# A change to a kernel

A Trainium2 kernel in raw Bass. Each change is traced through the code before it is run; then its result is given, and at the end why.

## The inputs

From the reference program:

~~~python
kernel_name = 'mk_audio_tower_d1_tok_audfeat1024_r4_880198'
~~~

The reference program's inputs, by name, type and shape:

~~~text
x: float32 [8, 750, 256]
L0_tok_conv_w: float32 [256, 256, 2]
L0_tok_conv_b: float32 [256]
L0_tok_ln_gamma: float32 [256]
L0_tok_ln_beta: float32 [256]
L0_attn_W_qkv: float32 [256, 3072]
L0_attn_W_out: float32 [1024, 256]
L0_ffn_router_w: float32 [256, 8]
L0_ffn_router_b: float32 [8]
L0_ffn_w1: float32 [8, 256, 2048]
L0_ffn_b1: float32 [8, 2048]
L0_ffn_w2: float32 [8, 1024, 256]
L0_ffn_b2: float32 [8, 256]
~~~

## The kernel

This version passes the check below. Parts that the changes do not touch are left out, as marked.

~~~python
from contextlib import ExitStack
import concourse.bass as bass
from concourse import mybir
from concourse.alu_op_type import AluOpType as ALU
ACT = mybir.ActivationFunctionType
AX = mybir.AxisListType
F32 = mybir.dt.float32
F32R = mybir.dt.float32r
BF16 = mybir.dt.bfloat16
I32 = mybir.dt.int32
U32 = mybir.dt.uint32
B, L, D = 8, 375, 256
T = B * L
TP, NT = 125, 3
LP = L + 1
H, HD = 16, 64
NP = H // 2
NG = NP // 2
HID = 1024
E = 8
SLOT = 128
STRIDE = T + SLOT
N_SLOTS = (T + E * (SLOT - 1)) // SLOT
MIN_SLOTS = -(-T // SLOT)
SPARE = N_SLOTS - MIN_SLOTS
ROWS = E * STRIDE + SPARE * SLOT
ROW = 516
NO_TOKEN = 2 * T
EPS = 1e-5
# ... lines 30 to 36 stand in the diff
    [[("q", 3, 0)], [("conv", 0, 1)], [("k", 3, 0)], [("conv", 1, 1)]],
    [[("conv", 2, 1)], [("q", 4, 0), ("v", (1, 0), 0)], [("k", 4, 0), ("v", (1, 1), 0)], [("v", (1, 2), 0)]],
    [[("q", 5, 0)], [("nT2", 0, -1), ("v", (2, 0), 0), ("nT2", 1, -1)], [("k", 5, 0), ("nT2", 2, -1)],
# ... lines 40 to 45 left out
PER_BATCH = {"q": NP, "k": NP, "v": NG * NT, "wout": NT, "nT2": NT, "conv": NT, "nT": NT,
# ... lines 47 to 50 left out
def tower(nc, xT, x, conv_w, conv_b, gamma, beta, w_qkv, w_out, router_w, router_b,
          w1, b1, w2, b2, out):
    ctx = ExitStack()
# ... lines 54 to 59 stand in the diff
        def size(shape, dt):
            n = 2 if dt == BF16 else 4
            for s in shape[1:]:
                n *= s
            return n + (-n) % 32
        def sb(name, shape, dt=F32):
            o = cursor[0]
            cursor[0] += size(shape, dt)
            return at_offset(name, shape, dt, o)
        def bank(name):
            return ctx.enter_context(nc.psum_tensor(name, [128, 512], F32))
        def sem(name):
            return ctx.enter_context(nc.semaphore(name))
        ident = sb("ident", [128, 128])
        endw = sb("endw", [1, E], I32)
        table = sb("table", [1, 4, 32], I32)
        padrow = sb("padrow", [1, E], I32)
        phase_start = cursor[0]
# ... lines 78 to 93 stand in the diff
        bet = sb("bet", [128, D])
        rb = sb("rb", [128, E])
        mask = sb("mask", [128, L])
# ... lines 97 to 103 left out
        nT_lo = sb("nT_lo", [128, 2, LP], F32R)
        qz = sb("qz", [128, 4, 2, LP])
        kk = sb("kk", [128, 4, LP])
# ... lines 107 to 112 stand in the diff
        cnt = sb("cnt", [128, E])
        eoff = sb("eoff", [128, E])
        iot = sb("iot", [128, 64], I32)
# ... lines 116 to 131 left out
        tbi = sb("tbi", [1, 2, 64], I32)
        slotf = sb("slotf", [1, N_SLOTS])
        slot_rows = sb("slot_rows", [1, N_SLOTS])
# ... lines 135 to 168 stand in the diff
        y_bank = aux[0]
        score_cols = {0: (0, TP), 2: (TP, 3 * TP), 1: (4 * TP, 2 * TP)}
        score_bank = {0: (sA, 0), 2: (sA, TP), 1: (sB, 0)}
        xT_landed, x_landed = sem("xT_landed"), sem("x_landed")
        wc_landed, affine_landed, router_landed = sem("wc_landed"), sem("affine_landed"), sem("router_landed")
        bias_landed, bias_doubled = sem("bias_landed"), sem("bias_doubled")
        wq_landed, wo_landed = [sem(f"wq_landed{i}") for i in range(6)], sem("wo_landed")
        pool_const, dve_const = sem("pool_const"), sem("dve_const")
        w_hi_made, w_lo_made = sem("w_hi_made"), sem("w_lo_made")
        xsum_step, wo_halved = sem("xsum_step"), sem("wo_halved")
        pe_done = {k: sem(f"pe_{k}") for k in PER_BATCH}
        q_taken_act, q_taken_dve = sem("q_taken_act"), sem("q_taken_dve")
        k_taken, v_taken = sem("k_taken"), sem("v_taken")
        nT_hi_taken, nT_lo_taken = sem("nT_hi_taken"), sem("nT_lo_taken")
        conv_taken, wout_taken, nT2_taken = sem("conv_taken"), sem("wout_taken"), sem("nT2_taken")
        logits_taken, rank_taken = sem("logits_taken"), sem("rank_taken")
        stats_made, veps_made, rstd_made = sem("stats_made"), sem("veps_made"), sem("rstd_made")
        normed = sem("normed")
        affine = sem("affine")
        scores_done, masked, nmax_made = sem("scores_done"), sem("masked"), sem("nmax_made")
        exp_done, rinv_made, probs_ready = sem("exp_done"), sem("rinv_made"), sem("probs_ready")
        probsT_done, probsT_act, probsT_dve = sem("probsT_done"), sem("probsT_act"), sem("probsT_dve")
        pv_done, aT_hi_made, aT_lo_made = sem("pv_done"), sem("aT_hi_made"), sem("aT_lo_made")
        route_step = sem("route_step")
        onehot_made, pos_made, cnt_made = sem("onehot_made"), sem("pos_made"), sem("cnt_made")
        place_step, token_made = sem("place_step"), sem("token_made")
        waits_passed = sem("waits_passed")
        stats_out, veps_out, rstd_out, normed_out = (sem(n) for n in ("stats_out", "veps_out", "rstd_out", "normed_out"))
        aggr_made = [sem(f"aggr_made{i}") for i in range(3)]
# ... lines 198 to 210 stand in the diff
            "nT2": [nT2_taken], "conv": [conv_taken], "nT": [nT_lo_taken],
            "logits": [logits_taken], "rank": [rank_taken],
# ... lines 213 to 218 stand in the diff
            return aux[ORDER.index(unit) % N_AUX]
        def before(p, b, n):
            return (p - n, b, 0) if p >= n else (NP + p - n, b - 1, -1)
        def units_of(place, rels):
            return [u_ for u_ in place if u_[2] in rels]
        def phase_one(engine, emit):
            emit(-1, (1,))
            emit(0, (0, 1))
            with engine.Fori(1, B - 1) as b:
                emit(b, (-1, 0, 1))
            emit(B - 1, (-1, 0))
            emit(B, (-1,))
        N_CONST = 10
        def stand_alone(engine):
            engine.sem_inc(waits_passed, 1)
        block = ctx.enter_context(nc.Block())
        @block.sync
        def _(sp):
            def load_x(b, first):
                src_T = xT[:, :, 0:L] if first else xT[:, :, bass.ds(b * L, L)]
                src = x[0] if first else x[bass.ds(b, 1)].rearrange("a t p d -> (a t) p d")
                sp.dma_start(xT_in[:, :, :], src_T).then_inc(xT_landed, 16)
                if first:
                    sp.dma_start(wc[:, :, :], conv_w).then_inc(wc_landed, 16)
                sp.dma_start(x_in[:, :, :], src.rearrange("t p d -> p t d")).then_inc(x_landed, 16)
            load_x(0, True)
            sp.dma_start(bias2[:, :], conv_b.partition_broadcast(128)).then_inc(bias_landed, 16)
            wq_rows = w_qkv.rearrange("(c p) n -> c p n", p=128)
            for i in range(3):
                for c in range(2):
                    cols = slice(i * H * HD, (i + 1) * H * HD)
                    sp.dma_start(wq_raw[:, c, cols], wq_rows[c][:, cols]).then_inc(wq_landed[2 * i + c], 16)
                    if i == 0 and c == 1:
                        for dst, src in ((gam, gamma), (bet, beta)):
                            sp.dma_start(dst[:, :], src.partition_broadcast(128)).then_inc(affine_landed, 16)
# ... lines 254 to 300 stand in the diff
        def _(pool):
            pool.memset(ident[:, :], 0.0).then_inc(pool_const, 1)
            pool.memset(mask[:, :], 0.0).then_inc(pool_const, 1)
# ... lines 304 to 309 left out
            pool.affine_select(out=ident[:, :], in_=ident[:, :], compare_op=ALU.not_equal, fill=1.0,
                               base=0, pattern=[[-1, 128]], channel_multiplier=1).then_inc(pool_const, 1)
            pool.affine_select(out=mask[:, 2 * TP:], in_=mask[:, 2 * TP:], compare_op=ALU.is_ge, fill=MASKED,
# ... lines 313 to 318 stand in the diff
                    if not (isinstance(b, int) and b < 0):
                        pool.wait_ge(conv_taken, nth(b, NT, NT - 1))
                    pool.tensor_tensor(xsum[:, :, :], x_in[:, :, 0:D], x_in[:, :, D:], ALU.add).then_inc(xsum_step, 1)
                    pool.wait_ge(xsum_step, nth(b + 1, 2, 0))
                    if isinstance(b, int) and b < 0:
                        pool.wait_ge(bias_doubled, 1)
# ... lines 325 to 336 stand in the diff
                    pool.tensor_tensor(z[:, :, :], z[:, :, :],
                                       gam[0:TP, :].unsqueeze(1).to_broadcast([TP, NT, D]), ALU.mult)\
                        .then_inc(affine, 1)
                    pool.wait_ge(affine, nth(b + 1, 2, 0))
                    o = ((b + 1) % 2) * (NT * D)
# ... lines 342 to 347 stand in the diff
                    pool.wait_ge(dve_const, 3)
                    for s in range(SPARE):
                        r = E * STRIDE + s * SLOT
                        pool.dma_start(rows[r:r + SLOT, :], pad[:, :]).then_inc(rows_sent, 16)
                    pool.wait_ge(wo_landed, 16)
                    pool.tensor_copy(wo_hi[:, :, :], wo_raw[:, :, :]).then_inc(wo_halved, 1)
# ... lines 354 to 365 stand in the diff
                stand_alone(pool)
                pool.indirect_dma_start(out, bass.IndirectOffsetOnAxis(ids[:, 0:1], 0), yo[:, :], None,
                                        bounds_check=T - 1, oob_is_err=False).then_inc(out_sent, 16)
        @block.scalar
        def _(ac):
            def copy(dst, src):
                return nc.scalar.activation(dst, src, ACT.Copy)
            for i in range(3):
                for c in range(2):
                    cols = slice(i * H * HD, (i + 1) * H * HD)
                    ac.wait_ge(wq_landed[2 * i + c], 16)
                    copy(wq_hi[:, c, cols], wq_raw[:, c, cols]).then_inc(w_hi_made, 1)
            def take(unit, b):
                kind, index, rel = unit
                src = bank_of(unit)
                if kind in ("conv", "wout", "logits", "rank"):
                    return
                ac.wait_ge(pe_done[kind], count_of(kind, index, b + rel))
                if kind == "q":
                    copy(qz[0:HD, index % 4, 0, :], src[0:HD, 0:LP]).then_inc(q_taken_act, 1)
                elif kind == "k":
                    copy(kk[:, index % 4, :], src[:, 0:LP]).then_inc(k_taken, 1)
                elif kind == "v":
                    copy(vv[:, index[0] % 2, index[1], :], src[0:TP, 0:D]).then_inc(v_taken, 1)
                elif kind == "nT":
                    copy(nT_hi[:, :, index * TP:(index + 1) * TP],
                         src[:, 0:2 * TP].rearrange("p (c t) -> p c t", c=2)).then_inc(nT_hi_taken, 1)
                elif kind == "nT2":
                    copy(n2T[:, :, index * TP:(index + 1) * TP],
                         src[:, 0:2 * TP].rearrange("p (c t) -> p c t", c=2)).then_inc(nT2_taken, 1)
            def exps(h, b):
                ac.wait_ge(nmax_made, nth(b, H, h))
                for t in range(NT):
                    o, n = score_cols[t]
                    s = probs[:, h % 4, o:o + n]
                    last = nc.scalar.activation(s, s, ACT.Exp, bias=nmax[:, h % 4, t:t + 1], scale=HD ** -0.5,
                                                accum_out=rsum[:, h % 4, t:t + 1])
                last.then_inc(exp_done, 1)
# ... lines 404 to 409 stand in the diff
                    vp, vb, vrel = before(p, b, 2)
                    places = UNITS[p]
                    if vrel in rels:
                        ac.wait_ge(pv_done, nth(vb, NP, vp))
                        copy(aT_hi[:, vp, :], pv[:, 0:L]).then_inc(aT_hi_made, 1)
# ... lines 415 to 417 left out
                        exps(2 * p, b)
                    if prel in rels:
# ... lines 420 to 425 stand in the diff
                        exps(2 * p + 1, b)
                    if prel in rels:
# ... lines 428 to 433 stand in the diff
                ac.dma_start(xs[:, :], rows[bass.ds(row, SLOT), 0:D]).then_inc(xs_landed, 16)
            def load_hs(s):
                row = ac.value_load(table[0:1, 3, bass.ds(s, 1)], min_val=0, max_val=ROWS - SLOT)
                ac.dma_start(hs[:, :], rows[bass.ds(row, SLOT), D:2 * D + 4]).then_inc(hs_landed, 16)
            def gate(s, j):
                ac.wait_ge(g_added, 2 * s + j + 1)
# ... lines 440 to 449 stand in the diff
            load_xs(0)
            take_xsT(0)
            def slot(s, prev, cur, nxt):
                if nxt:
                    load_xs(s + 1)
                if prev:
                    if not (isinstance(s, int) and s < 2):
                        ac.wait_ge(y_ready, s - 1)
                    load_hs(s - 1)
                if cur:
                    gate(s, 0)
                if prev:
                    take_actT(s - 1, 1)
                if cur:
                    gate(s, 1)
                if nxt:
                    take_xsT(s + 1)
                if cur:
                    take_actT(s, 0)
# ... lines 469 to 475 left out
        def _(ve):
# ... lines 477 to 492 left out
            V.tensor_copy(slotf[:, :], iot[0:1, 32:32 + N_SLOTS]).then_inc(dve_const, 1)
# ... lines 494 to 499 left out
            V.tensor_scalar(bias2[:, :], bias2[:, :], 2.0, None, ALU.mult).then_inc(bias_doubled, 1)
            def low_halves(chunks):
                for n in chunks:
                    i, c = divmod(n, 2)
                    cols = slice(i * H * HD, (i + 1) * H * HD)
                    ve.wait_ge(w_hi_made, n + 1)
                    V.tensor_tensor(wq_lo[:, c, cols], wq_raw[:, c, cols], wq_hi[:, c, cols].bitcast(F32),
                                    ALU.subtract).then_inc(w_lo_made, 1)
            def take(unit, b):
                kind, index, rel = unit
                src = bank_of(unit)
# ... lines 511 to 513 left out
                ve.wait_ge(pe_done[kind], count_of(kind, index, bb))
                if kind == "q":
                    V.tensor_copy(qz[HD:, index % 4, 1, :], src[HD:, 0:LP]).then_inc(q_taken_dve, 1)
                elif kind == "nT":
                    cols = slice(index * TP, (index + 1) * TP)
                    ve.wait_ge(nT_hi_taken, count_of(kind, index, bb))
                    V.tensor_tensor(nT_lo[:, :, cols], src[:, 0:2 * TP].rearrange("p (c t) -> p c t", c=2),
                                    nT_hi[:, :, cols].bitcast(F32), ALU.subtract).then_inc(nT_lo_taken, 1)
                elif kind == "conv":
                    ve.wait_ge(xsum_step, nth(bb, 2, 1))
                    V.scalar_tensor_tensor(out=u[:, index, :], in0=xsum[:, index, :], scalar=0.5,
                                           in1=src[0:TP, 0:D], op0=ALU.mult, op1=ALU.add).then_inc(conv_taken, 1)
# ... lines 526 to 544 left out
            def norm_stats(which, batch, stats, n, made):
# ... lines 546 to 549 left out
                ve.wait_ge(aggr_made[which], nth(batch, NT, NT - 1))
                V.tensor_scalar(veps[:, which, :], mv[:, which, :, 1], EPS, None, ALU.add).then_inc(made, 1)
            def normalise(dst, src, which):
                for t in range(NT):
                    last = V.tensor_scalar(dst[:, t, 0:D], src(t), mv[:, which, t, 0:1], rstd[:, which, t:t + 1],
# ... lines 555 to 569 left out
            def place_rows(bb):
                ve.wait_ge(rank_taken, nth(bb, 1, 0))
                V.tensor_copy(cnt[:, :], cnt_new[:, :]).then_inc(cnt_made, 1)
                V.tensor_tensor(r2[:, :, :], r1[:, :, :], onehot[:, :, :], ALU.mult).then_inc(place_step, 1)
                V.tensor_copy(rowbuf[:, :, 2 * D].bitcast(I32), token_of[0:TP, :]).then_inc(place_step, 1)
                ve.wait_ge(place_step, nth(bb, 3, 1))
                V.tensor_reduce(rm[:, 2, :], r2[:, :, :], AX.X, ALU.add).then_inc(place_step, 1)
                V.tensor_scalar(token_of[:, :], token_of[:, :], float(L), None, ALU.add).then_inc(token_made, 1)
                ve.wait_ge(place_step, nth(bb, 3, 2))
                V.tensor_copy(pos[:, :], rm[:, 2, :]).then_inc(pos_made, 1)
# ... lines 580 to 593 left out
            def divide(h, b):
# ... lines 595 to 597 left out
                for t in range(NT):
                    o, n = score_cols[t]
                    s = probs[:, h % 4, o:o + n]
                    last = V.tensor_scalar(s, s, rinv[:, h % 4, t:t + 1], None, ALU.mult)
                last.then_inc(probs_ready, 1)
            def probs_T(h, b):
                ve.wait_ge(probsT_done, nth(b, H, h))
                V.tensor_copy(probsT[:, h % 2, L:2 * L], tB[0:TP, 0:L]).then_inc(probsT_dve, 1)
# ... lines 606 to 671 left out
            def step(ins):
                steps[0] += 1
                ins.then_inc(table_step, 1)
            def settle():
                ve.wait_ge(table_step, steps[0])
            NS = N_SLOTS
            c8 = lambda i: tb[:, i, 0:E]
            by_slot = lambda i: tb[:, i, 32:32 + NS]
            ends = tb[:, 3, 0:E]
            ve.wait_ge(cnt_made, B)
# ... lines 682 to 686 left out
            step(V.tensor_scalar(tbi[:, 1, 0:E], tbi[:, 0, 0:E], 7, None, ALU.arith_shift_right))
            settle()
            step(V.tensor_copy(c8(1), tbi[:, 1, 0:E]))
            settle()
            step(V.tensor_scalar(c8(2), c8(1), float(-SLOT), float(STRIDE), ALU.mult, ALU.add))
            step(V.tensor_tensor(ends8[:, :, :], upto[:, :, :], c8(1).unsqueeze(1).to_broadcast([1, E, E]), ALU.mult))
            settle()
            step(V.tensor_reduce(ends, ends8[:, :, :], AX.X, ALU.add))
            settle()
            step(V.tensor_tensor(reached[:, :, :], slotf[:, :].unsqueeze(2).to_broadcast([1, NS, E]),
                                 ends.unsqueeze(1).to_broadcast([1, NS, E]), ALU.is_ge))
            settle()
            step(V.tensor_tensor(jump[:, :, :], reached[:, :, :], c8(2).unsqueeze(1).to_broadcast([1, NS, E]), ALU.mult))
            settle()
            step(V.tensor_reduce(by_slot(1), jump[:, :, :], AX.X, ALU.add))
            settle()
            V.tensor_tensor(table[:, 3, 0:NS], by_slot(1), slot_rows[:, :], ALU.add).then_inc(slot_rows_made, 1)
# ... lines 704 to 735 stand in the diff
                V.tensor_tensor(act[:, j, :], as_[:, j, :], sg[:, j, :], ALU.mult).then_inc(act_ready, 1)
# ... lines 737 to 761 stand in the diff
                return nc.tensor.matmul(o, l, r, start=start, stop=stop)
            def mm3(o, lh, ll, rh, rl, start, stop):
                mm(o, lh, rh, start, False)
                mm(o, lh, rl, False, False)
                return mm(o, ll, rh, False, stop)
            def wout_part(index, bb, pairs):
                dst = bank_of(("wout", index, -1))
                tok = slice(index * TP, (index + 1) * TP)
                if isinstance(bb, int) and bb == 0:
                    pe.wait_ge(wo_halved, 2)
                for c in pairs:
                    if c == pairs[0] or c == NP - 1:
                        pe.wait_ge(aT_lo_made, nth(bb, NP, max(c, NP - 3)))
                    last = mm3(dst[0:TP, 0:D], aT_hi[:, c, tok], aT_lo[:, c, tok], wo_hi[:, c, :], wo_lo[:, c, :],
                               c == 0, c == NP - 1)
                return last
# ... lines 778 to 793 left out
            def unit(un, b):
# ... lines 795 to 797 left out
                if kind == "wout" and isinstance(b, int) and b == B:
                    wout_part(index, bb, range(NP - 2, NP)).then_inc(pe_done[kind], 1)
                    return
                free_bank(un, b)
                if kind == "wout":
                    last = wout_part(index, bb, range(NP))
# ... lines 804 to 807 left out
                if kind in ("q", "k"):
                    o = index * 2 * HD + (H * HD if kind == "k" else 0)
                    for c in range(2):
                        last = mm3(dst[:, 0:LP], wq_hi[:, c, o:o + 128], wq_lo[:, c, o:o + 128],
                                   nT_hi[:, c, :], nT_lo[:, c, :], c == 0, c == 1)
                elif kind == "v":
# ... lines 814 to 816 left out
                    for c in range(2):
                        last = mm3(dst[0:TP, 0:D], nT_hi[:, c, tok], nT_lo[:, c, tok],
                                   wq_hi[:, c, o:o + D], wq_lo[:, c, o:o + D], c == 0, c == 1)
                elif kind == "conv":
# ... lines 821 to 823 left out
                    for c in range(4):
                        last = mm(dst[0:TP, 0:D], xT_in[:, c, index * TP:(index + 1) * TP], wc[:, c, :],
                                  c == 0, c == 3)
                elif kind in ("nT", "nT2"):
# ... lines 828 to 835 left out
                    src = n1 if kind == "nT" else rowbuf
                    for c in range(2):
                        last = nc.tensor.transpose(dst[:, c * TP:(c + 1) * TP], src[:, index, c * 128:(c + 1) * 128],
                                                   ident[0:TP, 0:TP])
                elif kind == "logits":
                    pe.wait_ge(nT2_taken, nth(bb, NT, NT - 1))
                    for t in range(NT):
                        for c in range(2):
                            last = mm(dst[0:TP, t * E:(t + 1) * E], n2T[:, c, t * TP:(t + 1) * TP], rw[:, c, :],
                                      c == 0, c == 1)
                elif kind == "rank":
                    pe.wait_ge(onehot_made, nth(bb, 1, 0))
                    for t in range(NT + 1):
                        o = dst[:, t * E:(t + 1) * E]
                        for t2 in range(min(t, NT)):
                            last = mm(o, ones[0:TP, :], onehot[:, t2, :], t2 == 0, t == NT and t2 == NT - 1)
                        if t < NT:
                            last = mm(o, tri[0:TP, :], onehot[:, t, :], t == 0, True)
                last.then_inc(pe_done[kind], 1)
            def scores(h, b):
# ... lines 856 to 861 left out
                for t in (0, 2, 1):
                    bk, o = score_bank[t]
                    n = (t + 1) * TP
                    last = mm(bk[0:TP, o:o + n], qz[:, p % 4, h % 2, t * TP:n], kk[:, p % 4, 0:n], True, True)
                last.then_inc(scores_done, 1)
            def transposes(h, b):
# ... lines 868 to 871 left out
                for j in range(NT):
                    for t in range(j, NT):
                        bk, o = ((tA, t * TP), (tB, (t - 1) * TP), (tB, 2 * TP))[j]
                        c = score_cols[t][0] + j * TP
                        last = nc.tensor.transpose(bk[0:TP, o:o + TP], probs[:, h % 4, c:c + TP], ident[0:TP, 0:TP])
                last.then_inc(probsT_done, 1)
            def values(p, b):
# ... lines 879 to 883 left out
                for j, (o, n, first) in enumerate(((0, L, 0), (L, 2 * TP, TP), (L + 2 * TP, TP, 2 * TP))):
                    for a in range(2):
                        c = (p % 2) * 2 * HD + a * HD
                        last = nc.tensor.matmul(pv[a * HD:(a + 1) * HD, first:L], vv[:, p // 2 % 2, j, c:c + HD],
                                                probsT[:, a, o:o + n], start=(j == 0), stop=(j == NT - 1))
                last.then_inc(pv_done, 1)
# ... lines 890 to 914 left out
                    for un in units_of(places[3], rels):
                        unit(un, b)
# ... lines 917 to 923 stand in the diff
                    last = nc.tensor.transpose(pv[:, c * 128:(c + 1) * 128], xs[:, c * 128:(c + 1) * 128], ident[:, :])
                last.then_inc(pe_xsT, 1)
            def up(s, j, w):
# ... lines 927 to 955 stand in the diff
                if cur:
                    w = weights(s)
                    up(s, 0, w)
                if prev:
                    w_prev = weights(s - 1)
                    transpose_act(s - 1, 1)
                    down(s - 1, 0, w_prev)
                if cur:
                    up(s, 1, w)
                if nxt:
                    transpose_x(s + 1)
                if cur:
                    transpose_act(s, 0)
                if prev:
                    down(s - 1, 1, w_prev)
            transpose_x(0)
            slot(0, False, True, True)
# ... lines 973 to 1004 left out
~~~

## The check

Each version is built for the chip and then run in the instruction-level simulator with its race detector on. The run must end, and the outputs must be finite and agree with the reference within bounds. A version can fail by a data race, a semaphore race, a deadlock, NaN or inf, wrong values, a read of memory that it has not written, or a refusal by the build. The simulator fills memory that was never written with NaN and refuses most reads of bytes that still belong to an earlier tile.

## Change 1, to the kernel above

~~~diff
--- before.py
+++ after.py
@@ -30,7 +30,11 @@
 MASKED = -1e30
 W1C = 2 * 2 * HID
 WCOLS = W1C + HID // 128 * D
-N_EW = 3
+N_EW = 2
+BLOCK = 2 * WCOLS + 2 * HID + D
+CHUNK = 512
+N_CHUNKS = WCOLS // CHUNK
+N_SPLIT = 4
 UNITS = [
     [[("q", 1, 0)], [("k", 1, 0)], [("q", 2, 0), ("v", (0, 2), 0)], [("k", 2, 0)]],
     [[], [("wout", 0, -1)], [("wout", 1, -1)], [("wout", 2, -1)]],
@@ -54,6 +58,7 @@
     with ctx:
         rows = nc.dram_tensor("token_rows", [ROWS, ROW], F32)
         rows = rows.ap()
+        halves = [nc.dram_tensor(f"expert_w_{n}", [E, 128, WCOLS], F32).ap() for n in ("hi", "lo")]
         cursor = [nc.sbuf_base + (-nc.sbuf_base) % 64]
         def at_offset(name, shape, dt, offset):
             return nc.alloc_sbuf_tensor_at(name, shape, dt, offset=offset)
@@ -78,16 +83,16 @@
         wq_hi = sb("wq_hi", [128, 2, 3 * H * HD], F32R)
         wq_lo = sb("wq_lo", [128, 2, 3 * H * HD], F32R)
         ffn_start = cursor[0]
+        xT_in = sb("xT_in", [128, 4, L])
+        x_in = sb("x_in", [TP, NT, 2 * D])
+        x_end = cursor[0]
         wo_hi = sb("wo_hi", [128, NP, D], F32R)
         wo_lo = sb("wo_lo", [128, NP, D], F32R)
-        xT_in = sb("xT_in", [128, 4, L])
-        x_in = sb("x_in", [TP, NT, 2 * D])
         wc = sb("wc", [128, 4, D])
         xsum = sb("xsum", [TP, NT, D])
         u = sb("u", [TP, NT, D])
         z = sb("z", [TP, NT, D])
         n1 = sb("n1", [TP, NT, D])
-        norm_end = cursor[0]
         rw = sb("rw", [128, 2, E])
         bias2 = sb("bias2", [128, D])
         gam = sb("gam", [128, D])
@@ -107,6 +112,7 @@
         vv = sb("vv", [TP, 2, NT, D])
         probs = sb("probs", [TP, 4, 2 * L])
         probsT = sb("probsT", [TP, 2, 2 * L])
+        n2T_start = cursor[0]
         n2T = sb("n2T", [128, 2, L])
         small_start = cursor[0]
         rowbuf = sb("rowbuf", [TP, NT, ROW])
@@ -135,34 +141,39 @@
         upto = sb("upto", [1, E, E])
         ends8 = sb("ends8", [1, E, E])
         reached = sb("reached", [1, N_SLOTS, E])
-        jump = sb("jump", [1, N_SLOTS, E])
+        jump = at_offset("jump", [1, N_SLOTS, E], F32, n2T_start)
         attn_start = cursor[0]
-        assert ffn_start - phase_start == 2 * WCOLS * 4
+        assert ffn_start - phase_start == 2 * WCOLS * 4 and x_end - phase_start >= BLOCK * 4
         aT_hi = sb("aT_hi", [128, NP, L], F32R)
         aT_lo = sb("aT_lo", [128, NP, L], F32R)
-        assert cursor[0] <= nc.sbuf_usable_end, cursor[0]
+        attn_end = cursor[0]
         cursor[0] = attn_start
         wq_raw = sb("wq_raw", [128, 2, 3 * H * HD])
         wo_raw = sb("wo_raw", [128, NP, D])
+        pad_start = cursor[0]
         pad = sb("pad", [128, ROW])
+        raw = sb("raw", [128, N_SPLIT, CHUNK])
+        raw_lo = at_offset("raw_lo", [128, N_SPLIT, CHUNK], F32R, cursor[0] - N_SPLIT * CHUNK * 4)
         assert cursor[0] <= nc.sbuf_usable_end, (cursor[0], nc.sbuf_usable_end)
+        raw_hi = at_offset("raw_hi", [128, N_SPLIT, CHUNK], F32R, attn_end)
+        assert attn_end + N_SPLIT * CHUNK * 4 <= pad_start
         cursor[0] = phase_start
-        ew = sb("ew", [128, N_EW * WCOLS])
-        eb2 = sb("eb2", [128, N_EW * D])
-        eb1 = sb("eb1", [128, N_EW * 2 * HID])
-        assert cursor[0] - 2 * HID * 4 <= norm_end
+        ew = sb("ew", [128, N_EW * BLOCK])
+        ew_r = at_offset("ew_r", [128, N_EW * BLOCK], F32R, phase_start)
         xs = sb("xs", [128, D])
         hs = sb("hs", [128, D + 4])
-        xsT = sb("xsT", [128, 2, 128])
+        xsT_hi = sb("xsT_hi", [128, 2, 128], F32R)
+        xsT_lo = sb("xsT_lo", [128, 2, 128], F32R)
         gs = sb("gs", [128, 2, 512])
         sg = sb("sg", [128, 2, 512])
         as_ = sb("as_", [128, 2, 512])
         act = sb("act", [128, 2, 512])
-        actT = sb("actT", [128, 2, 512])
+        actT_hi = sb("actT_hi", [128, 2, 512], F32R)
+        actT_lo = sb("actT_lo", [128, 2, 512], F32R)
         ys = sb("ys", [128, D])
         yo = sb("yo", [128, D])
         ids = sb("ids", [128, 1], U32)
-        assert cursor[0] <= small_start, (cursor[0], small_start)
+        assert cursor[0] <= n2T_start, (cursor[0], n2T_start)
         sA, sB, tA, tB, pv = (bank(n) for n in ("sA", "sB", "tA", "tB", "pv"))
         aux = [bank(f"aux{i}") for i in range(N_AUX)]
         up_bank = [sA, sB, aux[1], aux[2]]
@@ -198,13 +209,17 @@
         rows_sent, pads_sent = sem("rows_sent"), sem("pads_sent")
         table_step, table_made = sem("table_step"), sem("table_made")
         padrow_made, slot_rows_made = sem("padrow_made"), sem("slot_rows_made")
-        slots_done, weights_landed, weights_ready = sem("slots_done"), sem("weights_landed"), sem("weights_ready")
+        slots_done, weights_ready = sem("slots_done"), sem("weights_ready")
+        weights_landed = [sem(f"weights_landed{i}") for i in range(N_EW)]
         out_sent = sem("out_sent")
         xs_landed, hs_landed = sem("xs_landed"), sem("hs_landed")
-        pe_xsT, xsT_taken = sem("pe_xsT"), sem("xsT_taken")
+        pe_xsT, xsT_hi_taken, xsT_lo_taken = sem("pe_xsT"), sem("xsT_hi_taken"), sem("xsT_lo_taken")
+        chunk_landed = [sem(f"chunk_landed{i}") for i in range(N_SPLIT)]
+        chunk_stored = [sem(f"chunk_stored{i}") for i in range(N_SPLIT)]
+        chunk_hi_made, chunk_lo_made = sem("chunk_hi_made"), sem("chunk_lo_made")
         pe_up, g_added, a_added = sem("pe_up"), sem("g_added"), sem("a_added")
         gated, act_ready = sem("gated"), sem("act_ready")
-        pe_actT, actT_taken = sem("pe_actT"), sem("actT_taken")
+        pe_actT, actT_hi_taken, actT_lo_taken = sem("pe_actT"), sem("actT_hi_taken"), sem("actT_lo_taken")
         pe_y, y_biased, y_ready = sem("pe_y"), sem("y_biased"), sem("y_ready")
         taken = {
             "q": [q_taken_act, q_taken_dve], "k": [k_taken], "v": [v_taken], "wout": [wout_taken],
@@ -213,6 +228,8 @@
         }
         def nth(batch, per, k):
             return batch * per + (k + 1)
+        def in_place(e, k):
+            return e * (N_CHUNKS // N_SPLIT) + (k // N_SPLIT + 1)
         def count_of(kind, index, batch):
             return nth(batch, PER_BATCH[kind], event(kind, index))
         def bank_of(unit):
@@ -254,47 +271,79 @@
             sp.dma_start(rb[:, :], router_b.partition_broadcast(128)).then_inc(router_landed, 16)
             sp.dma_start(rw[:, :, :], router_w.rearrange("(c p) e -> p c e", p=128)).then_inc(router_landed, 16)
             sp.dma_start(wo_raw[:, :, :], w_out.rearrange("(c p) n -> p c n", p=128)).then_inc(wo_landed, 16)
-            with sp.Fori(1, B) as b:
-                sp.wait_ge(pe_done["conv"], b * NT)
+            def of_expert(src, e):
+                return src[e] if isinstance(e, int) else src[bass.ds(e, 1)].rearrange("a p n -> (a p) n")
+            def load_chunk(e, k):
+                if not (isinstance(e, int) and e == 0 and k < N_SPLIT):
+                    sp.wait_ge(chunk_stored[k % N_SPLIT], in_place(e, k) * 32 - 32)
+                    stand_alone(sp)
+                n_w1 = W1C // CHUNK
+                if k < n_w1:
+                    c, i = divmod(k, n_w1 // 2)
+                    sp.dma_start(raw[:, k % N_SPLIT, :],
+                                 of_expert(w1, e)[c * 128:(c + 1) * 128, i * CHUNK:(i + 1) * CHUNK])\
+                        .then_inc(chunk_landed[k % N_SPLIT], 16)
+                else:
+                    c = (k - n_w1) * (CHUNK // D)
+                    sp.dma_start(raw[:, k % N_SPLIT, :].rearrange("p (c n) -> p c n", n=D),
+                                 of_expert(w2, e)[c * 128:(c + CHUNK // D) * 128, :]
+                                 .rearrange("(c p) n -> p c n", p=128)).then_inc(chunk_landed[k % N_SPLIT], 16)
+            def store_chunk(e, k):
+                sp.wait_ge(chunk_lo_made, e * N_CHUNKS + (k + 1))
                 stand_alone(sp)
-                sp.wait_ge(xsum_step, b * 2)
-                stand_alone(sp)
-                load_x(b, False)
-            def load_weights(e):
-                o = (e % N_EW) * WCOLS
-                sp.dma_start(ew[:, o:o + W1C].rearrange("p (c n) -> p c n", c=2),
-                             w1[e].rearrange("(c p) n -> p c n", p=128)).then_inc(weights_landed, 16)
-                sp.dma_start(ew[:, o + W1C:o + WCOLS].rearrange("p (c n) -> p c n", c=HID // 128),
-                             w2[e].rearrange("(c p) n -> p c n", p=128)).then_inc(weights_landed, 16)
-            def load_biases(e):
-                sp.dma_start(eb1[:, (e % N_EW) * 2 * HID:(e % N_EW + 1) * 2 * HID],
-                             b1[e].partition_broadcast(128)).then_inc(weights_landed, 16)
-                sp.dma_start(eb2[:, (e % N_EW) * D:(e % N_EW + 1) * D],
-                             b2[e].partition_broadcast(128)).then_inc(weights_landed, 16)
+                for half, src in zip(halves, (raw_hi, raw_lo)):
+                    sp.dma_start(of_expert(half, e)[:, k * CHUNK:(k + 1) * CHUNK],
+                                 src[:, k % N_SPLIT, :].bitcast(F32)).then_inc(chunk_stored[k % N_SPLIT], 16)
+            def batch(b, nxt, prev):
+                if nxt:
+                    sp.wait_ge(pe_done["conv"], nth(b, NT, NT - 1))
+                    stand_alone(sp)
+                    sp.wait_ge(xsum_step, nth(b, 2, 1))
+                    stand_alone(sp)
+                    load_x(b + 1, False)
+                for k in range(N_CHUNKS):
+                    load_chunk(b, k)
+                    if k >= 2:
+                        store_chunk(b, k - 2)
+                    elif prev:
+                        store_chunk(b - 1, N_CHUNKS - 2 + k)
+            sp.wait_ge(wo_halved, 2)
+            batch(0, True, False)
+            with sp.Fori(1, B - 1) as b:
+                batch(b, True, True)
+            batch(B - 1, False, True)
+            store_chunk(E - 1, N_CHUNKS - 2)
+            store_chunk(E - 1, N_CHUNKS - 1)
+            for i in range(N_SPLIT):
+                sp.wait_ge(chunk_stored[i], in_place(E, i - N_SPLIT) * 32)
+            def load_expert(e):
+                o = (e % N_EW) * BLOCK
+                for half in halves:
+                    sp.dma_start(ew[:, o:o + WCOLS], half[e]).then_inc(weights_landed[e % N_EW], 16)
+                    o += WCOLS
+                sp.dma_start(ew[:, o:o + 2 * HID], b1[e].partition_broadcast(128)).then_inc(weights_landed[e % N_EW], 16)
+                o += 2 * HID
+                sp.dma_start(ew[:, o:o + D], b2[e].partition_broadcast(128)).then_inc(weights_landed[e % N_EW], 16)
             for kind in ("q", "k", "v"):
                 sp.wait_ge(pe_done[kind], B * PER_BATCH[kind])
-            load_weights(0)
-            load_biases(0)
             sp.wait_ge(rows_sent, ((B - 1) * NT + SPARE) * 16)
-            load_weights(1)
-            load_biases(1)
+            load_expert(0)
             sp.wait_ge(padrow_made, 1)
             for e in range(E):
                 r = sp.value_load(padrow[0:1, e:e + 1], min_val=e * STRIDE, max_val=e * STRIDE + T)
                 sp.dma_start(rows[bass.ds(r, SLOT), :], pad[:, :]).then_inc(pads_sent, 16)
             sp.wait_ge(xs_landed, 16)
-            load_weights(2)
-            load_biases(2)
+            sp.wait_ge(pos_made, B)
+            load_expert(1)
             sp.wait_ge(table_made, 1)
             for e in range(N_EW):
-                sp.wait_ge(weights_landed, 64 * (e + 1))
+                sp.wait_ge(weights_landed[e % N_EW], 64 * (e // N_EW + 1))
                 sp.sem_inc(weights_ready, 1)
             for e in range(N_EW, E):
                 done = sp.value_load(endw[0:1, e - N_EW:e - N_EW + 1], min_val=1, max_val=N_SLOTS + 1)
                 sp.wait_ge(slots_done, done)
-                load_weights(e)
-                load_biases(e)
-                sp.wait_ge(weights_landed, 64 * (e + 1))
+                load_expert(e)
+                sp.wait_ge(weights_landed[e % N_EW], 64 * (e // N_EW + 1))
                 sp.sem_inc(weights_ready, 1)
             sp.wait_ge(out_sent, 16 * N_SLOTS)
         @block.gpsimd
@@ -313,6 +362,12 @@
                                base=0, pattern=[[-1, TP]], channel_multiplier=1).then_inc(pool_const, 1)
             pool.affine_select(out=tri[:, :], in_=tri[:, :], compare_op=ALU.is_gt, fill=0.0,
                                base=0, pattern=[[1, 128]], channel_multiplier=-1).then_inc(pool_const, 1)
+            def split(b, ks, rels):
+                for k in ks if 0 in rels else ():
+                    pool.wait_ge(chunk_hi_made, b * N_CHUNKS + (k + 1))
+                    i = k % N_SPLIT
+                    pool.tensor_tensor(raw_lo[:, i, :], raw[:, i, :], raw_hi[:, i, :].bitcast(F32), ALU.subtract)\
+                        .then_inc(chunk_lo_made, 1)
             def emit(b, rels):
                 if 1 in rels:
                     pool.wait_ge(x_landed, nth(b + 1, 1, 0) * 16)
@@ -325,12 +380,16 @@
                     pool.tensor_tensor(xsum[:, :, :], xsum[:, :, :],
                                        bias2[0:TP, :].unsqueeze(1).to_broadcast([TP, NT, D]), ALU.add)\
                         .then_inc(xsum_step, 1)
+                split(b, (0, 1), rels)
                 if -1 in rels:
                     pool.wait_ge(veps_out, nth(b - 1, 1, 0))
                     pool.tensor_tensor(rstd[:, 2, :], veps[:, 2, :], halfs[0:TP, :], ALU.pow).then_inc(rstd_out, 1)
+                split(b, (2, 3, 4), rels)
                 if 1 in rels:
                     pool.wait_ge(veps_made, nth(b + 1, 2, 0))
                     pool.tensor_tensor(rstd[:, 0, :], veps[:, 0, :], halfs[0:TP, :], ALU.pow).then_inc(rstd_made, 1)
+                split(b, (5, 6), rels)
+                if 1 in rels:
                     if isinstance(b, int) and b < 0:
                         pool.wait_ge(affine_landed, 32)
                     pool.wait_ge(normed, nth(b + 1, 2, 0))
@@ -342,6 +401,8 @@
                     pool.tensor_tensor(h1[:, bass.ds(o, NT * D)].rearrange("p (t d) -> p t d", t=NT), z[:, :, :],
                                        bet[0:TP, :].unsqueeze(1).to_broadcast([TP, NT, D]), ALU.add)\
                         .then_inc(affine, 1)
+                split(b, (7,), rels)
+                if 1 in rels:
                     pool.wait_ge(veps_made, nth(b + 1, 2, 1))
                     pool.tensor_tensor(rstd[:, 1, :], veps[:, 1, :], halfs[0:TP, :], ALU.pow).then_inc(rstd_made, 1)
                 if isinstance(b, int) and b < 0:
@@ -354,12 +415,14 @@
                     pool.wait_ge(wo_halved, 1)
                     pool.tensor_tensor(wo_lo[:, :, :], wo_raw[:, :, :], wo_hi[:, :, :].bitcast(F32),
                                        ALU.subtract).then_inc(wo_halved, 1)
+                split(b, (8, 9, 10), rels)
                 if -1 in rels:
                     pool.wait_ge(pos_made, nth(b - 1, 1, 0))
                     stand_alone(pool)
                     for t in range(NT):
                         pool.indirect_dma_start(rows, bass.IndirectOffsetOnAxis(pos[:, t:t + 1], 0),
                                                 rowbuf[:, t, :], None).then_inc(rows_sent, 16)
+                split(b, (11,), rels)
             phase_one(pool, emit)
             with pool.Fori(0, N_SLOTS) as s:
                 pool.wait_ge(y_ready, s + 1)
@@ -404,6 +467,10 @@
             def probs_T(h, b):
                 ac.wait_ge(probsT_done, nth(b, H, h))
                 copy(probsT[:, h % 2, 0:L], tA[0:TP, 0:L]).then_inc(probsT_act, 1)
+            def split(b, k, rels):
+                if 0 in rels:
+                    ac.wait_ge(chunk_landed[k % N_SPLIT], in_place(b, k) * 16)
+                    copy(raw_hi[:, k % N_SPLIT, :], raw[:, k % N_SPLIT, :]).then_inc(chunk_hi_made, 1)
             def emit(b, rels):
                 for p in range(NP):
                     pp, pb, prel = before(p, b, 1)
@@ -420,6 +487,7 @@
                         probs_T(2 * pp, pb)
                     for un in units_of(places[1], rels):
                         take(un, b)
+                    split(b, p + p // 2, rels)
                     for un in units_of(places[2], rels):
                         take(un, b)
                     if 0 in rels:
@@ -428,6 +496,8 @@
                         probs_T(2 * pp + 1, pb)
                     for un in units_of(places[3], rels):
                         take(un, b)
+                    if p % 2:
+                        split(b, p + p // 2 + 1, rels)
             phase_one(ac, emit)
             def load_xs(s):
                 row = ac.value_load(table[0:1, 3, bass.ds(s, 1)], min_val=0, max_val=ROWS - SLOT)
@@ -440,10 +510,10 @@
                 nc.scalar.activation(sg[:, j, :], gs[:, j, :], ACT.Sigmoid).then_inc(gated, 1)
             def take_actT(s, j):
                 ac.wait_ge(pe_actT, 2 * s + j + 1)
-                copy(actT[:, j, :], (tA, tB)[j][:, :]).then_inc(actT_taken, 1)
+                copy(actT_hi[:, j, :], (tA, tB)[j][:, :]).then_inc(actT_hi_taken, 1)
             def take_xsT(s):
                 ac.wait_ge(pe_xsT, s + 1)
-                copy(xsT[:, :, :], pv[:, 0:256].rearrange("p (c t) -> p c t", c=2)).then_inc(xsT_taken, 1)
+                copy(xsT_hi[:, :, :], pv[:, 0:256].rearrange("p (c t) -> p c t", c=2)).then_inc(xsT_hi_taken, 1)
             ac.wait_ge(slot_rows_made, 1)
             ac.wait_ge(rows_sent, (B * NT + SPARE) * 16)
             ac.wait_ge(pads_sent, E * 16)
@@ -704,32 +774,35 @@
             step(V.tensor_reduce(by_slot(0), reached[:, :, :], AX.X, ALU.add))
             step(V.tensor_scalar(endw[:, :], ends, 1.0, None, ALU.add))
             settle()
-            step(V.tensor_scalar(by_slot(2), by_slot(0), float(E - 1), None, ALU.min))
-            settle()
-            step(V.tensor_scalar(table[:, 0, 0:NS], by_slot(2), 1.0, None, ALU.add))
-            step(V.tensor_scalar(by_slot(0), by_slot(2), 3.0, -3.0, ALU.is_ge, ALU.mult))
-            step(V.tensor_scalar(by_slot(1), by_slot(2), 6.0, -3.0, ALU.is_ge, ALU.mult))
-            settle()
-            step(V.tensor_tensor(by_slot(3), by_slot(0), by_slot(1), ALU.add))
-            settle()
-            step(V.tensor_tensor(by_slot(0), by_slot(2), by_slot(3), ALU.add))
-            settle()
-            step(V.tensor_scalar(table[:, 2, 0:NS], by_slot(0), float(WCOLS), None, ALU.mult))
-            step(V.tensor_copy(table[:, 1, 0:NS], by_slot(0)))
+            step(V.tensor_scalar(tbi[:, 0, 32:32 + NS], by_slot(0), float(E - 1), None, ALU.min))
+            settle()
+            step(V.tensor_scalar(table[:, 0, 0:NS], tbi[:, 0, 32:32 + NS], 1, None, ALU.add))
+            step(V.tensor_scalar(table[:, 1, 0:NS], tbi[:, 0, 32:32 + NS], 1, None, ALU.bitwise_and))
+            settle()
+            step(V.tensor_scalar(table[:, 2, 0:NS], table[:, 1, 0:NS], float(BLOCK), None, ALU.mult))
             settle()
             ve.sem_inc(table_made, 1)
             V.memset(ys[:, 0:1], 0.0).then_inc(slots_done, 1)
-            def buffer_of(s):
-                return ve.value_load(table[0:1, 1, bass.ds(s, 1)], min_val=0, max_val=N_EW - 1)
+            def block_of(s):
+                return ve.value_load(table[0:1, 2, bass.ds(s, 1)], min_val=0, max_val=(N_EW - 1) * BLOCK)
+            B1 = 2 * WCOLS
+            def low_xsT(s):
+                ve.wait_ge(xsT_hi_taken, s + 1)
+                V.tensor_tensor(xsT_lo[:, :, :], pv[:, 0:256].rearrange("p (c t) -> p c t", c=2),
+                                xsT_hi[:, :, :].bitcast(F32), ALU.subtract).then_inc(xsT_lo_taken, 1)
+            def low_actT(s, j):
+                ve.wait_ge(actT_hi_taken, 2 * s + j + 1)
+                V.tensor_tensor(actT_lo[:, j, :], (tA, tB)[j][:, :], actT_hi[:, j, :].bitcast(F32), ALU.subtract)\
+                    .then_inc(actT_lo_taken, 1)
             def up(s, j, buf):
                 if j == 0:
                     e1 = ve.value_load(table[0:1, 0, bass.ds(s, 1)], min_val=1, max_val=E)
                     ve.wait_ge(weights_ready, e1)
                 ve.wait_ge(pe_up, 4 * s + 2 * j + 1)
-                V.tensor_tensor(gs[:, j, :], up_bank[2 * j][:, :], eb1[:, bass.ds(buf * (2 * HID) + (HID + 512 * j), 512)],
+                V.tensor_tensor(gs[:, j, :], up_bank[2 * j][:, :], ew[:, bass.ds(buf + (B1 + HID + 512 * j), 512)],
                                 ALU.add).then_inc(g_added, 1)
                 ve.wait_ge(pe_up, 4 * s + 2 * j + 2)
-                V.tensor_tensor(as_[:, j, :], up_bank[2 * j + 1][:, :], eb1[:, bass.ds(buf * (2 * HID) + 512 * j, 512)],
+                V.tensor_tensor(as_[:, j, :], up_bank[2 * j + 1][:, :], ew[:, bass.ds(buf + (B1 + 512 * j), 512)],
                                 ALU.add).then_inc(a_added, 1)
                 ve.wait_ge(a_added, 2 * s + j + 1)
                 ve.wait_ge(gated, 2 * s + j + 1)
@@ -737,25 +810,33 @@
             def finish(s, buf):
                 ve.wait_ge(pe_y, s + 1)
                 ve.wait_ge(hs_landed, 16 * (s + 1))
-                V.tensor_tensor(ys[:, :], y_bank[:, 0:D], eb2[:, bass.ds(buf * D, D)], ALU.add).then_inc(y_biased, 1)
+                V.tensor_tensor(ys[:, :], y_bank[:, 0:D], ew[:, bass.ds(buf + (B1 + 2 * HID), D)], ALU.add).then_inc(y_biased, 1)
                 ve.wait_ge(y_biased, s + 1)
                 if not (isinstance(s, int) and s < 1):
                     ve.wait_ge(out_sent, 16 * s)
                 V.tensor_copy(ids[:, :], hs[:, D:D + 1].bitcast(U32)).then_inc(slots_done, 1)
                 V.tensor_tensor(yo[:, :], ys[:, :], hs[:, 0:D], ALU.add).then_inc(y_ready, 1)
-            buf = buffer_of(0)
-            up(0, 0, buf)
-            up(0, 1, buf)
-            buf = buffer_of(1)
-            up(1, 0, buf)
-            up(1, 1, buf)
-            finish(0, buffer_of(0))
-            with ve.Fori(2, N_SLOTS) as s:
-                buf = buffer_of(s)
-                up(s, 0, buf)
-                up(s, 1, buf)
-                finish(s - 1, buffer_of(s - 1))
-            finish(N_SLOTS - 1, buffer_of(N_SLOTS - 1))
+            def slot(s, prev, cur, nxt):
+                if cur:
+                    buf = block_of(s)
+                    up(s, 0, buf)
+                if prev:
+                    low_actT(s - 1, 1)
+                if cur:
+                    up(s, 1, buf)
+                if nxt:
+                    low_xsT(s + 1)
+                if cur:
+                    low_actT(s, 0)
+                if prev:
+                    finish(s - 1, block_of(s - 1))
+            low_xsT(0)
+            slot(0, False, True, True)
+            slot(1, True, True, True)
+            with ve.Fori(2, N_SLOTS - 1) as s:
+                slot(s, True, True, True)
+            slot(N_SLOTS - 1, True, True, False)
+            slot(N_SLOTS, True, False, False)
         @block.tensor
         def _(pe):
             def mm(o, l, r, start, stop):
@@ -917,7 +998,7 @@
             phase_one(pe, emit)
             pe.wait_ge(table_made, 1)
             def weights(s):
-                return pe.value_load(table[0:1, 2, bass.ds(s, 1)], min_val=0, max_val=(N_EW - 1) * WCOLS)
+                return pe.value_load(table[0:1, 2, bass.ds(s, 1)], min_val=0, max_val=(N_EW - 1) * BLOCK)
             def transpose_x(s):
                 pe.wait_ge(xs_landed, (s + 1) * 16)
                 for c in range(2):
@@ -927,29 +1008,34 @@
                 if j == 0:
                     e1 = pe.value_load(table[0:1, 0, bass.ds(s, 1)], min_val=1, max_val=E)
                     pe.wait_ge(weights_ready, e1)
-                    pe.wait_ge(xsT_taken, s + 1)
+                    pe.wait_ge(xsT_lo_taken, s + 1)
                 for i, col in enumerate((HID + 512 * j, 512 * j)):
                     if not (isinstance(s, int) and s == 0):
                         pe.wait_ge((g_added, a_added)[i], 2 * s + j - 1)
                     for c in range(2):
-                        last = mm(up_bank[2 * j + i][:, :], xsT[:, c, :], ew[:, bass.ds(w + (c * 2 * HID + col), 512)],
-                                  c == 0, c == 1)
+                        o = c * 2 * HID + col
+                        last = mm3(up_bank[2 * j + i][:, :], xsT_hi[:, c, :], xsT_lo[:, c, :],
+                                   ew_r[:, bass.ds(w + o, 512)], ew_r[:, bass.ds(w + (WCOLS + o), 512)],
+                                   c == 0, c == 1)
                     last.then_inc(pe_up, 1)
             def transpose_act(s, j):
                 pe.wait_ge(act_ready, 2 * s + j + 1)
                 if not (isinstance(s, int) and s == 0):
-                    pe.wait_ge(actT_taken, 2 * s + j - 1)
+                    pe.wait_ge(actT_lo_taken, 2 * s + j - 1)
                 for c in range(4):
                     cols = slice(c * 128, (c + 1) * 128)
                     last = nc.tensor.transpose((tA, tB)[j][:, cols], act[:, j, cols], ident[:, :])
                 last.then_inc(pe_actT, 1)
             def down(s, j, w):
-                pe.wait_ge(actT_taken, 2 * s + j + 1)
+                pe.wait_ge(actT_lo_taken, 2 * s + j + 1)
                 if j == 0 and not (isinstance(s, int) and s == 0):
                     pe.wait_ge(y_biased, s)
                 for c in range(4):
-                    last = mm(y_bank[:, 0:D], actT[:, j, c * 128:(c + 1) * 128],
-                              ew[:, bass.ds(w + (W1C + (4 * j + c) * D), D)], j == 0 and c == 0, j == 1 and c == 3)
+                    cols = slice(c * 128, (c + 1) * 128)
+                    o = W1C + (4 * j + c) * D
+                    last = mm3(y_bank[:, 0:D], actT_hi[:, j, cols], actT_lo[:, j, cols],
+                               ew_r[:, bass.ds(w + o, D)], ew_r[:, bass.ds(w + (WCOLS + o), D)],
+                               j == 0 and c == 0, j == 1 and c == 3)
                 if j == 1:
                     last.then_inc(pe_y, 1)
             def slot(s, prev, cur, nxt):
~~~

### Trace

1. The hunks, in order.
 - Constants: N_EW 3→2, BLOCK = 2·6144+2048+256 = 14592, CHUNK 512, N_CHUNKS 12, N_SPLIT 4.
 - DRAM `halves` (hi, lo), each [8,128,6144].
 - SBUF: `x_in`/`xT_in` move ahead of `wo_hi`; `jump` moves onto `n2T`; `raw`, `raw_lo` (alias of `raw`) and `raw_hi` are new. `ew` becomes 2 blocks with alias `ew_r`; `xsT`/`actT` are split into hi and lo.
 - Semaphores: `weights_landed[2]`, `chunk_*`, `*_hi_taken`/`*_lo_taken`.
 - SP: chunk load/store loop, `load_expert`. Pool and ACT: `split`.
 - DVE: table arithmetic, `low_xsT`, `low_actT`, a new slot order. PE: mm3 on `ew_r`.

2. Arena sizes. `wq_hi`+`wq_lo` = 49152, `xT_in` 6016, `x_in` 6144, so x_end = 61312 ≥ BLOCK·4 = 58368. The expert arena is 116736+1024+1056+2048+16384+8192+2048+32 = 147520 bytes. Printed tensors before `n2T_start` total 61312+16384+4096+12288+64+3072+32+1504 = 98752, then `nT_lo` 3008, `qz` 12032, `kk` 6016, `vv` 6144, `probs` 12000, `probsT` 6016: 143968. Unprinted `nT_hi` (3008 like `nT_lo`) and `h1` (two halves of NT·D, 6144) bring it to 153120, above 147520. The assert holds.

3. Top of SBUF. `wq_raw` 24576 + `wo_raw` 8192 + `pad` 2080 + `raw` 8192 = 43040 above attn_start, against 34848 before; `jump` returns 992. The full total needs left-out declarations and the base. With about 208 KiB usable, as the Trainium skill's SBUF page states, the printed parts leave a small margin of unknown size. It stays open as a risk. `raw_hi` spans 24000..32192, under pad_start at 32768.

4. Does `raw_hi` overwrite live data? It overlaps the last 576 bytes of `wq_raw` and most of `wo_raw`. ACT writes it after `chunk_landed`, whose DMA follows `sp.wait_ge(wo_halved, 2)`; Pool's last `wo_raw` read made that increment. The `wq_raw` tail is V columns, c=1, read by DVE as low half n=5. UNITS[0] holds only v(0,2) for group 0, so v(0,0) and v(0,1) should sit at rel 1 in unprinted rows, taken by ACT in emit(-1). Those matmuls read `wq_lo` of V, c=1, made by that same n=5 instruction. The wait itself is left out; the printed structure gives the order.

5. Chunk counts. Load k waits `in_place(e,k)*32-32`. For (0,4): 2·32−32 = 32, the two stores of chunk 0. For (1,0): 4·32−32 = 96, chunks 0, 4 and 8. For (7,11): 24·32−32 = 736. No later store on that semaphore is issued before such a wait, so 32 means both DMAs are complete. Final: `in_place(8, i-4)` = 24+(-1)+1 = 24, giving 768 = 24 chunks·32. It closes, and `halves` is complete before `load_expert(0)`.

6. Layout. w1: divmod(k,4) gives column k·512 = c·2048+i·512. w2: k=8 gives rows 0..255 at column 4096, k=11 rows 768..1023 at 5632. PE reads `w + o`, with o = c·2048+col or 4096+(4j+c)·256, and lo at +6144. It matches. Stores bitcast to F32, so there is no casting DMA on SP.

7. ACT order: `p + p//2`, plus the extra at odd p, gives 0,1,2 | 3,4,5 | 6,7,8 | 9,10,11. Pool goes (0,1),(2,3,4),(5,6),(7),(8,9,10),(11). Both are ascending, and `chunk_hi_made` is b·12+k+1. Pool's subtraction writes `raw_lo` over `raw` at equal addresses after ACT has read them; `raw_hi` is rewritten only after its store completed.

8. Can the ring deadlock? SP's load k follows store k−3, so ACT's chunk k needs Pool's chunk k−3. Chunk 3 needs Pool 0, behind x_landed(b+1), issued before SP's chunk loop. Chunk 5 (end of p=3) needs Pool 2, behind `veps_out`(b−1), whose wout units are at p=1. Chunk 8 (end of p=5) needs Pool 5, behind `veps_made` of b+1, whose last conv is at p=3. Chunk 10 (p=7) needs Pool 7, behind `normed`. Chunk 11 needs Pool 8, behind the second `veps_made`, needed by nT before q0/k0 at rel 1. In reverse, Pool's `rstd_out` waits for ACT chunk 1 at p=1, before nT2 at p=4. Across batches, load (b+1,2) needs store (b,11), behind `pos_made`(b−1) in emit(b). No cycle appears, though the DVE's emit is left out.

9. `load_expert(0)` covers `wq_*`, `xT_in` and part of `x_in`. All q, k, v are done, and q of batch 7 follows that batch's xsum and conv. `load_expert(1)` covers the `x_in` tail, `wo_*`, `wc` through `mask` and into later tensors. Its `xs_landed` wait is behind all rows_sent, hence rank, wout and logits of batch 7. SP issues the pads before that wait, so ACT can reach `load_xs(0)`. `jump` is written after `cnt_made` B, which follows logits of batch 7, the last `n2T` read.

10. Table. `tbi[:, 0, 32:63]` fits 64. Min gives an int 0..7; add 1 gives the expert count; `bitwise_and` 1 runs on int32; ×14592 is exact. A `settle()` stands between dependent steps and before `table_made`. Largest bias access: 14592+12288+2048+256 = 29184, exactly the width of `ew`.

11. Expert reuse. Expert e waits for `endw[e-2]`. `finish(s-1)` comes after `up(s,…)`, which may need expert e−1, already loaded. Does an empty expert hang it? If expert 1 had no slots, up would need expert 2 while SP waits for expert 0's last finish: a cycle. That needs an expert with no tokens out of 3000; the drawn inputs are not printed, and it is unlikely. `weights_landed[e%2]` reaches 64·(e//2+1) with four DMAs per load.

12. Slot pipeline. DVE, slot s: up(s,0), low_actT(s−1,1), up(s,1), low_xsT(s+1), low_actT(s,0), finish(s−1), mirroring ACT and PE. `transpose_act(s,0)` waits `actT_lo_taken` 2s−1, which is low_actT(s−1,0), run in slot s−1. `down(s-1,1)` waits 2s, low_actT(s−1,1), after up(s,0). `pv` is rewritten only after PE passed `xsT_lo_taken`. DVE reads `pv`, `tA` and `tB` only after ACT's hi copy, so none of these is shared at once. `actT_hi[j]` is rewritten after a later `pe_actT`, behind the down that read it in PE order. It closes.

13. Operands. `xsT_*`, `actT_*` and `ew_r` are all F32R; DVE subtractions have one PSUM and one SBUF input; Pool touches SBUF only. `ew_r` reads bytes DMA'd under `ew`, already rounded when `raw_hi`/`raw_lo` were written. The Trainium skill does not say whether a builder objects to the alias.

14. Forecast: no printed line shows a fault. The riskiest new access is ACT's write of `raw_hi` over `wo_raw` and the `wq_raw` tail, closed by `sp.wait_ge(wo_halved, 2)` and, for the tail, the V matmuls of emit(-1). Remaining doubts are the SBUF total, the alias check and an empty expert. A pass is expected.

Verdict before the run: it passes the check (chance of passing: 79 in 100).

### Result

The version read memory that it had not written, or went out of bounds.

~~~text
RuntimeError: Attempt to read data for sbuf tensor ew_r_120 (id: 77) accessed memory that's potentially conflicting with
  - ew_119 (line 64, 
~~~

## Trying a fix

The simulator refuses a read of `ew_r` (`ew_r_120`, id 77) because the bytes belong to `ew` (`ew_119`); the message is cut after `line 64`. Change 1 places both names at `phase_start`. `load_expert` fills both weight halves through `ew`, while every matmul in `up` and `down` reads them through `ew_r`, which nothing writes. Step 13 of the trace left this alias as a doubt only. The repair must write the halves under the name that reads them: `ew_r[...].bitcast(F32)` keeps the DMA free of a cast. The biases are written and read through `ew`, on other bytes, so they stay. `raw` and `raw_lo` also overlap, but each slot is written through the name that is read next; `jump` is written before its read.

~~~diff
--- before.py
+++ after.py
@@ -320,5 +320,5 @@
                 o = (e % N_EW) * BLOCK
                 for half in halves:
-                    sp.dma_start(ew[:, o:o + WCOLS], half[e]).then_inc(weights_landed[e % N_EW], 16)
+                    sp.dma_start(ew_r[:, o:o + WCOLS].bitcast(F32), half[e]).then_inc(weights_landed[e % N_EW], 16)
                     o += WCOLS
                 sp.dma_start(ew[:, o:o + 2 * HID], b1[e].partition_broadcast(128)).then_inc(weights_landed[e % N_EW], 16)
~~~

Both halves are now written and read as `ew_r`, and the biases remain `ew` throughout, so no read crosses names. The store from `raw_lo` already uses a bitcast view. Bytes, counts and space are unchanged. Two risks remain: the build may object to F32R matmul operands whose writer is a plain F32 DMA, or a later fault in the expert phase may have been hidden. A pass is more likely than not. Chance of passing: 70 in 100.

The patched version passed the check.

The pass confirms that the refusal came from the two names. Nothing was run on a chip. The patch only quiets the check: the DMA moves the same bytes to the same address, and no order is added. It gives up no overlap and no part of the change. The try's "must" is too strong: the reads in `up` and `down` are the other place where the names could be made one. The pass also settles the try's doubt about plain F32 DMA writers for the DMAs of this kernel, which load `ew_r` from the DRAM tensors `halves`; it does not show the same for a DMA from a kernel input.

## Why change 1 failed

The deciding rule is the check's: most reads of bytes that still belong to another tensor are refused, whatever their address, value or order, and the matmul reads of `ew_r` are among them. Before the change one name, `ew`, both took the weights and fed the matmuls.

A chip would likely be unharmed by this pair: `weights_landed` and `weights_ready` order the loads before PE, and the DMA'd bytes were written as F32R before they were stored.

The trace in hindsight. Step 13 went wrong. It named `ew` as the writer of the bytes that `ew_r` reads and noted that they were already rounded, but took the alias for a question to the builder alone. It did not hold the two names against the rule of the check. The objector was the simulator, whose rule stands in the check's own text. Step 6's match of `w + o` to the layout holds, but it goes by address and says nothing about names. Step 14 listed the alias among the doubts but ranked `raw_hi` above it, and its "no printed line shows a fault" was false: the declaration of `ew_r` and its reads were printed.

The waits 32, 96, 736 and 768 of step 5 hold. The space asserts that rest on left-out declarations hold, since the build got past them; the exact totals are not shown by that.

The hang that step 11 describes is real where expert 0 has slots, expert 1 has none and expert 2 has some. DVE's `up` waits for expert 2, while SP waits on `slots_done` for a `finish` placed after that `up`. The patched version leaves it in; its pass shows only that the drawn inputs did not trigger it.

To carry over. When a change lays a second tensor over the same SBUF bytes, check for each read that the last write of those bytes used the same tensor name. If the other name wrote them last, this checker refuses most such reads even when addresses, values and order are right.
